# A change to a kernel

A Trainium2 kernel in raw Bass. Each change is traced through the code before it is run; then its result is given, and at the end why.

## The inputs

From the reference program:

~~~python
kernel_name = 'mk_macaron_d1_jaxref_r4_484ca6'
~~~

The reference program's inputs, by name, type and shape:

~~~text
L0_attn_x: float32 [32, 512, 256]
L0_attn_Wq: float32 [256, 256]
L0_attn_Wk: float32 [256, 256]
L0_attn_Wv: float32 [256, 256]
L0_attn_Wf: float32 [256, 256]
L0_attn_g_norm_w: float32 [64]
L0_attn_Wo: float32 [256, 256]
L0_ffn_m1: float32 [256, 64]
L0_ffn_m2: float32 [64, 16, 64]
L0_ffn_mb: float32 [16, 64]
L0_ffn_w1: float32 [256, 16, 64]
L0_ffn_w2: float32 [64, 16, 256]
L0_ffn_b2: float32 [256]
~~~

## The kernel

This version passes the check below. Parts that the changes do not touch are left out, as marked.

~~~python
from contextlib import ExitStack
import concourse.bass as bass
from concourse import mybir
P = 128
class Tile:
    def __init__(self, n0, base, tiles, i=None, unroll=2):
        self.n = n0 if i is None else i * unroll + n0
        self.row = self.n - base
        self.slot = n0 % 2
        self.half = n0 // 2 if i is None else i * (unroll // 2) + n0 // 2
        self.ring = n0 % 4
        self.chunk = (n0 - base) % 4
        self.quarter = n0 // 4 if i is None else i * (unroll // 4) + n0 // 4
        self.seq = (n0 - base) // 4 if i is None else i * (unroll // 4) + (n0 - base) // 4
        self.last = base + tiles
    def has(self, lag):
        return not isinstance(self.n, int) or 0 <= self.n - lag < self.last
def after(eng, sem, tile, lag=0):
    if tile.has(lag):
        eng.wait_ge(sem, tile.n + (1 - lag))
def after_dma(eng, sems, tile, lag=0):
    if tile.has(lag):
        eng.wait_ge(sems[tile.slot], tile.half * 16 + 16 * (1 - lag // 2))
def after_ring_dma(eng, sems, tile, lag=0):
    if tile.has(lag):
        back, ring = divmod(tile.ring - lag, 4)
        eng.wait_ge(sems[ring], tile.quarter * 16 + 16 * (1 + back))
class Phase:
    def __init__(self, stages, tiles, base, unroll, longest_lag, starts_at, opening=None, closing=None):
        self.stages = [(*entry, 0)[:3] for entry in stages]
        self.tiles, self.base, self.unroll, self.starts_at = tiles, base, unroll, starts_at
        self.opening, self.closing = opening, closing
        low = min(o for _, o, _ in self.stages)
        high = max(o for _, o, _ in self.stages)
        self.first, self.end = -high, tiles - low
        self.loop_from = -(-(longest_lag - low) // unroll) * unroll
        self.trips = (tiles - high - self.loop_from) // unroll
        self.loop_to = self.loop_from + self.trips * unroll
    def step(self, s, i=None):
        if s == self.first and self.opening:
            self.opening()
        for stage, offset, extra in self.stages:
            if i is not None or 0 <= s + offset < self.tiles + extra:
                stage(Tile(self.base + s + offset, self.base, self.tiles, i, self.unroll))
        if s == self.end - 1 and self.closing:
            self.closing()
def flow(eng, *phases):
    draining = []
    for phase in phases:
        filling = [(phase.starts_at + s, 1, phase, s) for s in range(phase.first, phase.loop_from)]
        for _, _, which, s in sorted(draining + filling, key=lambda e: e[:2]):
# ... lines 52 to 56 left out
    for _, _, which, s in draining:
        which.step(s)
def build(nc, a, out, tiles, d_model, d_ff, d2, d_low, heads):
    f32, f16, bf16 = mybir.dt.float32, mybir.dt.float16, mybir.dt.bfloat16
# ... lines 61 to 75 left out
    HD = d_model // heads
    PAIRS = d_model // P
# ... lines 78 to 82 left out
    with ctx:
        def sb(name, shape, dt=f32):
            return ctx.enter_context(nc.sbuf_tensor(name, shape, dt))
        def sem(name):
            return ctx.enter_context(nc.semaphore(name))
        def pair(name):
            return [sem(f"{name}0"), sem(f"{name}1")]
        def four(name):
            return [sem(f"{name}{r}") for r in range(4)]
        banks = ctx.enter_context(nc.psum_tensor("banks", [P, 8 * BANK], f32))
        def bank(first, count=1):
# ... lines 94 to 112 left out
        x_in = sb("x_in", [P, 2, d_model])
        x_res = sb("x_res", [P, 2, d_model])
        x_out = sb("x_out", [P, 2, d_model])
        step = sb("step", [P, GROUPS, d2 + 2], bf16)
        low_h1 = sb("low_h1", [P, 2, P], f16)
        low_hl = sb("low_hl", [P, 2, P], f16)
# ... lines 119 to 125 stand in the diff
        gates_out = sb("gates_out", [P, 2, 2, d_model])
        att_x_res = sb("att_x_res", [P, 2, d_model])
        att_x_out = sb("att_x_out", [P, 2, d_model])
        names = ["w1", "w2", "m1", "m2", "mb"]
        loaded = {n: sem(f"loaded_{n}") for n in names + ["b2", "wqkfv", "wo", "g"]}
        mb_rows_placed = sem("mb_rows_placed")
        ident_zeroed, ident_made = sem("ident_zeroed"), sem("ident_made")
        far_zeroed = sem("far_zeroed")
        consts_set, norm_consts_set = sem("consts_set"), sem("norm_consts_set")
        highs_made, lows_made = sem("highs_made"), sem("lows_made")
        mb_chain = sem("mb_chain")
        MASKS = 5 + P // HD
        masks_zeroed, masks_made, wo_scaled = sem("masks_zeroed"), sem("masks_made"), sem("wo_scaled")
        class Norm:
            def __init__(self, tag, x):
# ... lines 141 to 149 left out
                self.stats_made, self.moments_made = sem(f"{tag}_stats_made"), sem(f"{tag}_moments_made")
                self.var_eps_made, self.rstd_made = sem(f"{tag}_var_eps_made"), sem(f"{tag}_rstd_made")
                self.centred, self.normed = sem(f"{tag}_centred"), sem(f"{tag}_normed")
                self.turned = sem(f"{tag}_turned")
                self.high_made, self.low_made = sem(f"{tag}_xT_high_made"), sem(f"{tag}_xT_low_made")
            def load(self, sp, t, src_t):
                after(sp, self.centred, t, lag=2)
                sp.dma_start(self.x[:, t.slot], src_t[t.row]).then_inc(self.loaded[t.slot], 16)
# ... lines 158 to 169 left out
            def centre(self, pool, t):
                after(pool, self.moments_made, t)
                nc.gpsimd.tensor_tensor(self.var_eps[:, t.slot], self.moments[:, t.slot, 1:2], eps_col[:, 0:1],
                                        ALU.add).then_inc(self.var_eps_made, 1)
                after(pool, self.var_eps_made, t)
                nc.gpsimd.tensor_tensor(self.rstd[:, t.slot], self.var_eps[:, t.slot], minus_half[:, 0:1],
                                        ALU.pow).then_inc(self.rstd_made, 1)
                nc.gpsimd.tensor_tensor(self.xc[:, t.slot], self.x[:, t.slot],
                                        self.moments[:, t.slot, 0:1].broadcast_to([P, d_model]), ALU.subtract
                                        ).then_inc(self.centred, 1)
                after(pool, self.rstd_made, t)
                after(pool, self.centred, t)
                after(pool, self.turned, t, lag=2)
                nc.gpsimd.tensor_tensor(self.xn[:, t.slot], self.xc[:, t.slot],
                                        self.rstd[:, t.slot].broadcast_to([P, d_model]), ALU.mult
                                        ).then_inc(self.normed, 1)
            def turn(self, pe, t, xT_ps):
                after(pe, self.normed, t)
                after(pe, self.low_made, t, lag=1)
                for k in range(KD):
                    last = nc.tensor.transpose(xT_ps[:, k * P:(k + 1) * P], self.xn[:, t.slot, k * P:(k + 1) * P],
                                               ident32[:, :])
                last.then_inc(self.turned, 1)
# ... lines 193 to 197 left out
            def low(self, dve, t, xT_ps):
                after(dve, self.high_made, t)
                nc.vector.tensor_tensor(self.xT_hl[:, t.ring, 1], xT_ps.rearrange("p (k t) -> p k t", k=KD),
                                        self.xT_hl[:, t.ring, 0], ALU.subtract).then_inc(self.low_made, 1)
        norm = Norm("ffn", x_in)
        norm2 = Norm("att", x_out)
        with ExitStack() as staging:
# ... lines 205 to 248 left out
            def make_ffn_consts(pool):
# ... lines 250 to 261 left out
                nc.gpsimd.memset(eps_sum_col[:, :], EPS * HD).then_inc(norm_consts_set, 1)
# ... lines 263 to 266 left out
            def make_attention_consts(pool):
# ... lines 268 to 279 left out
                nc.gpsimd.tensor_tensor(tri_f[:, :], causal[:, :], half_f[:, :],
                                        ALU.subtract).then_inc(masks_made, 1)
# ... lines 282 to 289 left out
            def round_low_rank(act):
                nc.scalar.preload_act_table_set("natural_log_exp_and_others")
                act.wait_ge(loaded["m1"], 32)
                nc.scalar.activation(m1_hl[:, 0], m1_f[:, :, :], ACT.Copy, scale=S_LOW).then_inc(highs_made, 1)
                act.wait_ge(loaded["m2"], 32)
                nc.scalar.activation(m2_high2[:, :], m2_f[:, :], ACT.Copy, scale=S_LOW).then_inc(highs_made, 1)
            def round_up(act):
                act.wait_ge(loaded["w1"], 16)
                nc.scalar.activation(w1_hl[:, 0], w1_f[:, :, :], ACT.Copy, scale=S_UP).then_inc(highs_made, 1)
            def round_down(act):
                act.wait_ge(loaded["w2"], 32)
                nc.scalar.activation(w2_hl[:, 0], w2_f[:, :, :], ACT.Copy, scale=S_DOWN).then_inc(highs_made, 1)
                act.wait_ge(loaded["b2"], 16)
                nc.scalar.activation(half_b2[:, :], b2_f[:, :], ACT.Copy, scale=0.5).then_inc(highs_made, 1)
            def round_attention(act):
                act.wait_ge(loaded["wqkfv"], 64)
                nc.scalar.activation(wqkfv_hl[:, 0], wqkfv_f[:, :, :, :].rearrange("p k n d -> p k (n d)"),
                                     ACT.Copy, scale=S_ATT).then_inc(highs_made, 1)
                act.wait_ge(wo_scaled, 1)
                nc.scalar.activation(wo_hl[:, 0], wo_f[:, :, :], ACT.Copy, scale=S_ATT).then_inc(highs_made, 1)
# ... lines 310 to 313 left out
            def rest_of_low_rank_in(dve):
                dve.wait_ge(highs_made, 1)
                nc.vector.scalar_tensor_tensor(m1_hl[:, 1], m1_f[:, :, :], S_LOW, m1_hl[:, 0],
                                               ALU.mult, ALU.subtract).then_inc(lows_made, 1)
            def first_parts_of_bias(dve):
# ... lines 319 to 321 left out
                nc.vector.scalar_tensor_tensor(mb_rest[:, 0], mb_f[:, :], S_LOW, mb_parts[:, 0],
                                               ALU.mult, ALU.subtract).then_inc(mb_chain, 1)
# ... lines 324 to 334 left out
            def rest_of_up(dve):
                dve.wait_ge(highs_made, 3)
                nc.vector.scalar_tensor_tensor(w1_hl[:, 1], w1_f[:, :, :], S_UP, w1_hl[:, 0],
                                               ALU.mult, ALU.subtract).then_inc(lows_made, 1)
            def rest_of_down(dve):
                dve.wait_ge(highs_made, 4)
                nc.vector.scalar_tensor_tensor(w2_hl[:, 1], w2_f[:, :, :], S_DOWN, w2_hl[:, 0],
                                               ALU.mult, ALU.subtract).then_inc(lows_made, 1)
# ... lines 343 to 347 left out
            def rest_of_attention(dve):
                dve.wait_ge(highs_made, 6)
                nc.vector.scalar_tensor_tensor(wqkfv_hl[:, 1],
                                               wqkfv_f[:, :, :, :].rearrange("p k n d -> p k (n d)"), S_ATT,
                                               wqkfv_hl[:, 0], ALU.mult, ALU.subtract).then_inc(lows_made, 1)
                dve.wait_ge(highs_made, 7)
                nc.vector.scalar_tensor_tensor(wo_hl[:, 1], wo_f[:, :, :], S_ATT, wo_hl[:, 0],
                                               ALU.mult, ALU.subtract).then_inc(lows_made, 1)
        def three(dst, left, right, blocks):
            last = None
            for k in range(blocks):
                for lp, rp in ((0, 0), (0, 1), (1, 0)):
                    last = nc.tensor.matmul(dst, left(lp, k), right(rp, k), start=(k == 0 and lp == rp),
# ... lines 361 to 367 left out
        def ffn_phase(src, dst, base, starts_at, low_ps, res_ps, xT_ps, x1T_ps=None, projected=None):
# ... lines 369 to 371 left out
            D = d_model
# ... lines 373 to 376 left out
            def is_first(t):
                return isinstance(t.n, int) and t.row == 0
            def on_sync(sp):
                def load_residual(t):
                    after(sp, out_made, t, lag=2)
                    sp.dma_start(x_res[:, t.slot], src_t[t.row]).then_inc(res_loaded[t.slot], 16)
                def store(t):
# ... lines 384 to 392 stand in the diff
                def begin():
                    if in_first:
                        load_low_rank_in(sp)
# ... lines 396 to 398 left out
                def finish_stores():
                    for s in range(2):
                        if in_first:
                            sp.wait_ge(qkvf_stored[s], 16 * tiles // 2)
                            sp.wait_ge(gates_stored[s], 16 * tiles // 2)
                        sp.wait_ge(out_stored[s], 16 * (base + tiles) // 2)
                if in_first:
# ... lines 406 to 412 stand in the diff
                return Phase(stages, tiles, base, UNROLL, LONGEST_LAG, starts_at, begin, finish_stores)
            def on_gpsimd(pool):
                def add_bias(t):
# ... lines 416 to 420 left out
                stages = [(add_bias, -1), (lambda t: norm.centre(pool, t), 4)]
                def gate_low(t):
                    after(pool, S["gate_high"], t)
# ... lines 424 to 431 stand in the diff
                return Phase(stages, tiles, base, UNROLL, LONGEST_LAG, starts_at)
            def on_scalar(act):
                def mid_high(t):
# ... lines 435 to 438 left out
                def low_high(t):
                    after(act, low_done, t)
                    after(act, logits_done, t, lag=2)
                    nc.scalar.activation(low_hl[:, t.slot], low_ps, ACT.Copy).then_inc(low_high_made, 1)
                    nc.scalar.activation(low_h1[0:d_low, t.slot], low_ps[0:d_low, :],
                                         ACT.Copy).then_inc(low_h1_made, 1)
                def swish(t):
                    nc.scalar.preload_act_table_set("silu_and_others")
                    after(act, qk_projected, t)
# ... lines 448 to 456 stand in the diff
                                         ).then_inc(S["gate_exp"], 1)
                    after(act, S["gate_exp"], t)
                    after(act, S["gate_logsig"], t, lag=2)
                    nc.scalar.activation(lnone[:, t.slot], absgate[:, t.slot], ACT.Ln, bias=1.0
                                         ).then_inc(S["gate_ln"], 1)
                def gate_high(t):
                    after(act, S["gate_logsig"], t)
                    after_dma(act, gates_stored, t, lag=2)
                    nc.scalar.activation(gates_out[:, t.slot, 1], logsig[:, t.slot], ACT.Exp, scale=GATE)
                    nc.scalar.activation(halves_of(gates_out[:, t.slot])[:, 0], logsig[:, t.slot], ACT.Copy
                                         ).then_inc(S["gate_high"], 1)
                def scale_vf(t):
# ... lines 469 to 481 stand in the diff
                return Phase([(low_high, 2), high, (mid_high, 0)], tiles, base, UNROLL, LONGEST_LAG, starts_at)
            def on_vector(dve):
                groups = runmax[:, :].rearrange("p (g d) -> p g d", g=GROUPS)
# ... lines 485 to 503 left out
                def mid_low(t):
                    after(dve, mid_high_made, t)
                    nc.vector.scalar_tensor_tensor(midT_hl[:, t.slot, 1], mid_ps[t.slot], 0.0,
                                                   midT_hl[:, t.slot, 0], ALU.max,
                                                   ALU.subtract).then_inc(mid_low_made, 1)
                def low_low(t):
                    after(dve, low_high_made, t)
                    nc.vector.tensor_tensor(low_hl[d_low:P, t.slot], low_ps[d_low:P, :],
                                            low_hl[d_low:P, t.slot], ALU.subtract).then_inc(low_low_made, 1)
# ... lines 513 to 521 left out
                def low_of_x1(t):
                    after(dve, norm.stats_made, t, lag=-7)
                    after(dve, norm2.stats_made, t, lag=-1)
                    norm2.low(dve, t, x1T_ps)
# ... lines 526 to 532 stand in the diff
                              (lambda t: norm2.stats(dve, t, out_made), -2), (low_of_x1, -3),
                              (lambda t: norm.aggregate(dve, t), 4), (lambda t: norm2.aggregate(dve, t), -2),
                              (first_only(rest_of_low_rank_in, dve), 4), (first_only(first_parts_of_bias, dve), 4),
                              (lambda t: norm.low(dve, t, xT_ps), 3), (first_only(rest_of_low_rank_out, dve), 3),
# ... lines 537 to 541 left out
                stages = [(finish, -2), (lambda t: norm.stats(dve, t), 4), (low_low, 2), (first_max, 1),
# ... lines 543 to 545 left out
            def on_tensor(pe):
# ... lines 547 to 558 left out
                def turn_x1(t):
                    after(pe, runmax_made, t, lag=-3)
                    norm2.turn(pe, t, x1T_ps)
                def mask_logits(t):
                    if is_first(t) and in_first:
                        pe.wait_ge(highs_made, 2)
                        pe.wait_ge(lows_made, 2)
                        pe.wait_ge(mb_rows_placed, 16)
# ... lines 567 to 572 stand in the diff
                    after(pe, runmax_made, t, lag=1)
                    if in_first:
                        after(pe, norm.low_made, t, lag=-2)
                        after(pe, norm2.low_made, t, lag=4)
                    for c in range(2):
                        cols = slice(c * BANK, (c + 1) * BANK)
                        nc.tensor.matmul(logits_ps[:, cols], low_hl[:, t.slot], m2_high2[:, cols],
                                         start=True, stop=False)
                        last = nc.tensor.matmul(logits_ps[:, cols], low_h1[:, t.slot], m2_low_mb[:, cols],
                                                start=False, stop=True)
                    last.then_inc(logits_done, 1)
                def up(t):
# ... lines 585 to 589 left out
                    elif isinstance(t.n, int) and t.row == 1 and not in_first:
                        pe.wait_ge(S["logit_made"], tiles)
                        pe.wait_ge(S["decay_col_made"], tiles // CHUNKS * (CHUNKS - 1))
# ... lines 593 to 603 left out
                def pick(t):
# ... lines 605 to 607 left out
                    for c in range(KF):
                        cols = slice(c * P, (c + 1) * P)
                        last = nc.tensor.matmul(mid_ps[t.slot][:, cols], unpicked[:, t.slot, cols],
                                                far_ident[:, :], start=False, stop=True,
                                                skip_group_check=True)
                    last.then_inc(mid_picked, 1)
# ... lines 614 to 639 left out
                def project_qk(t):
# ... lines 641 to 646 left out
                    three(qkvf_ps[:, D:2 * D], lambda p, k: x1T[:, t.ring, p, k],
                          lambda p, k: wqkfv_hl[:, p, k, D:2 * D], KD).then_inc(qk_projected, 1)
                def project_vf(t):
# ... lines 650 to 654 left out
                    three(qkvf_ps[:, :], lambda p, k: norm2.xT_hl[:, t.ring, p, k],
                          lambda p, k: wqkfv_hl[:, p, k, 2 * D:4 * D], KD).then_inc(vf_projected, 1)
                if in_first:
                    stages = [(turn_x, 3), (turn_x1, -3), (up, 0), (pick, 0), (project_vf, -5), (low_rank, 2), (mask_logits, 1),
                              (project_qk, -5), (down, -1)]
                else:
                    stages = [(mask_logits, 1), (low_rank, 2), (up, 0), (pick, 0), (turn_x, 3), (down, -1)]
                return Phase(stages, tiles, base, UNROLL, LONGEST_LAG, starts_at)
            return on_sync, on_gpsimd, on_scalar, on_vector, on_tensor
        def attention_phase(src, projected, dst, starts_at):
# ... lines 665 to 667 left out
            D = d_model
            fb = sb
            bank_G, bank_T, bank_state, bank_pair = bank(0), bank(1), bank(2), bank(3, 2)
            bank_logits, bank_PtT, bank_o = bank(5), bank(6), bank(7)
            L_ps, col_ps = bank_logits[:, 0:D], bank_logits[:, D:D + PAIRS]
            o_ps, out_ps = bank_o[:, 0:D], bank_o[:, D:2 * D]
# ... lines 674 to 680 stand in the diff
            expnG = fb("expnG", [P, 2, D])
            decay_rows = fb("decay_rows", [P, 4, D])
# ... lines 683 to 689 stand in the diff
            minus_top = fb("minus_top", [P, 2, heads])
            prob = fb("prob", [P, 2, D])
            total = fb("total", [P, 2, heads])
            inv_total = fb("inv_total", [P, 2, heads])
            Pt = fb("Pt", [P, 2, D])
            state = fb("state", [P, 2, 2, PAIRS, P])
            state_sum = fb("state_sum", [P, 2, PAIRS, P])
# ... lines 697 to 708 left out
            def pairs_of(ap):
                return ap.rearrange("p (a c) -> p a c", a=PAIRS)
# ... lines 711 to 714 left out
            def after_chunk(eng, sem, t, counted, lag=0):
                chunk = (t.chunk - lag) % CHUNKS
                if chunk in counted and t.has(lag):
                    seq = t.seq + (t.chunk - lag) // CHUNKS
                    eng.wait_ge(sem, seq * len(counted) + chunk - counted[0] + 1)
            def after_last_chunk(eng, sem, t, counted, lag):
                if (t.chunk - lag) % CHUNKS not in counted:
                    lag += 1
                after_chunk(eng, sem, t, counted, lag)
            def on_sync(sp):
                def load_gates(t):
                    after(sp, S["St_made"], t, lag=4)
                    sp.dma_start(gates[:, t.ring], gates_by_tile[t.row]).then_inc(gates_loaded[t.ring], 16)
                def load_mixed(t):
                    if t.chunk:
                        after_chunk(sp, S["decay_col_done"], t, LATER, lag=4)
                        sp.dma_start(mixed[:, t.ring], mixed_rows[t.row - 1, :, 0:1]
                                     ).then_inc(mixed_loaded[t.ring], 16)
                def load_qkv(t):
                    after(sp, S["o_done"], t, lag=4)
                    sp.dma_start(qkv[:, t.ring], projected[t.row]).then_inc(qkv_loaded[t.ring], 16)
                def load_residual(t):
                    after(sp, S["att_res_added"], t, lag=2)
                    sp.dma_start(x_res[:, t.slot], src_t[t.row]).then_inc(res_loaded[t.slot], 16)
                def store(t):
                    after(sp, S["att_res_added"], t)
                    sp.dma_start(dst_t[t.row], x_out[:, t.slot]).then_inc(att_stored[t.slot], 16)
                def begin():
                    for s in range(2):
                        sp.wait_ge(qkvf_stored[s], 16 * 16)
# ... lines 745 to 782 left out
            def on_scalar(act):
                def exp_sums(t):
# ... lines 785 to 789 left out
                    nc.scalar.activation(expG[:, t.ring], G_ps, ACT.Exp).then_inc(S["expG_made"], 1)
                    if t.chunk:
                        after_chunk(act, S["decay_own_made"], t, LATER, lag=4)
                        nc.scalar.activation(decay_rows[:, t.ring], decay_ps, ACT.Exp
                                             ).then_inc(S["decay_rows_made"], 1)
                        after_chunk(act, S["decay_col_done"], t, LATER)
                        after_chunk(act, S["Hv_made"], t, LATER, lag=4)
                        nc.scalar.activation(decay_col[:, t.ring], col_ps, ACT.Exp
                                             ).then_inc(S["decay_col_made"], 1)
# ... lines 799 to 807 stand in the diff
                    after(act, S["inv_total_made"], t, lag=2)
                    for h in range(heads):
                        cols = slice(h * HD, (h + 1) * HD)
                        last = nc.scalar.activation(prob[:, t.slot, cols], logit[:, t.slot, cols], ACT.Exp,
                                                    bias=minus_top[:, t.slot, h:h + 1],
                                                    accum_out=total[:, t.slot, h:h + 1])
                    last.then_inc(S["prob_made"], 1)
                def evacuate_PtT(t):
                    after(act, S["PtT_done"], t)
                    after(act, S["o_done"], t, lag=2)
                    nc.scalar.activation(PtT[:, t.slot], pairs_of(PtT_ps), ACT.Copy).then_inc(S["PtT_made"], 1)
# ... lines 819 to 831 left out
            def on_vector(dve):
                def make_St(t):
# ... lines 834 to 836 left out
                    nc.vector.scalar_tensor_tensor(St[:, t.ring], gates[:, t.ring, 1], 1.0, expnG[:, t.slot],
                                                   ALU.subtract, ALU.mult, reverse0=True
                                                   ).then_inc(S["St_made"], 1)
                def mask_AB(t):
# ... lines 841 to 843 left out
                    which = slice(0 if has_A else 1, 2 if has_B else 1)
                    count = which.stop - which.start
                    after(dve, S["A_done"], t)
                    after(dve, S["B_done"], t, lag=2)
                    after(dve, S["L_done"], t, lag=2)
                    after(dve, S["o_done"], t, lag=4)
                    nc.vector.tensor_tensor(
                        masked[:, t.slot, :, which].rearrange("p z b (a t) -> p z (b a) t", a=PAIRS),
                        pair_ps[:, :, which].rearrange("p z b (a t) -> p z (b a) t", a=PAIRS),
# ... lines 853 to 858 stand in the diff
                    after(dve, S["prob_made"], t, lag=2)
                    nc.vector.scalar_tensor_tensor(logit[:, t.slot], L_ps, QK_SCALE,
                                                   expG[:, t.ring], ALU.mult, ALU.mult
# ... lines 862 to 889 left out
                def decay_Hv(t):
                    if t.chunk:
# ... lines 892 to 894 left out
                        for a in range(PAIRS):
                            last = nc.vector.scalar_tensor_tensor(
                                state[:, t.slot, 1, a], state_sum[:, 1, a], decay_col[:, t.ring, a:a + 1],
                                own_head[:, :], ALU.mult, ALU.mult)
                        last.then_inc(S["Hv_made"], 1)
                def divide_o(t):
# ... lines 901 to 906 left out
                def sum_squares(t):
# ... lines 908 to 910 left out
                def o_low(t):
                    after(dve, S["o_high_made"], t)
                    nc.vector.tensor_tensor(oT[:, t.slot, 1], pairs_of(oT_ps), oT[:, t.slot, 0],
                                            ALU.subtract).then_inc(S["o_low_made"], 1)
                def finish(t):
                    after(dve, S["proj_done"], t)
                    after_dma(dve, res_loaded, t)
                    after_dma(dve, att_stored, t, lag=2)
# ... lines 919 to 925 stand in the diff
            def on_tensor(pe):
                def is_first(t):
                    return isinstance(t.n, int) and t.n == 0
                def transpose_kSt(t):
                    if is_first(t):
                        pe.wait_ge(runmax_made, tiles)
                        pe.wait_ge(norm.low_made, tiles)
# ... lines 933 to 963 stand in the diff
                        if t.chunk:
                            nc.tensor.matmul(dst[:, a * P:(a + 1) * P], left[:, a],
                                             state[:, t.slot, which, a], start=True, stop=True)
                        for z in range(2):
                            at = a * P + z * HD
                            last = nc.tensor.matmul(dst[:, at:at + HD], inner[:, z, a * P:(a + 1) * P],
                                                    right[:, at:at + HD], start=(t.chunk == 0),
                                                    stop=True,
                                                    skip_group_check=True)
                    last.then_inc(done, 1)
# ... lines 974 to 979 left out
                def read_out(t):
                    if is_first(t):
                        pe.wait_ge(swish_made, tiles)
# ... lines 983 to 987 left out
                def update_states(t):
                    if t.chunk < CHUNKS - 1:
                        if is_first(t):
                            pe.wait_ge(norm2.low_made, tiles)
                        after_last_chunk(pe, S["state_sum_made"], t, EARLIER, lag=1)
                        k, v = qkv[:, t.ring, 1], qkv[:, t.ring, 2]
                        for n, (left, right) in enumerate(((k, St[:, t.ring]), (St[:, t.ring], v))):
                            for a in range(PAIRS):
                                cols = slice(a * P, (a + 1) * P)
                                at = (n * PAIRS + a) * P
                                last = nc.tensor.matmul(bank_state[:, at:at + P], left[:, cols], right[:, cols],
                                                        start=True, stop=True)
                        last.then_inc(S["update_done"], 1)
                def log_gate_sums(t):
# ... lines 1002 to 1008 left out
                    for part in range(2):
                        last = nc.tensor.matmul(G_ps, ramp16[:, :], now[:, part],
                                                start=(part == 0), stop=(part == 1))
                    if t.chunk:
                        after_ring_dma(pe, mixed_loaded, t)
                        between = halves_of(mixed[:, t.ring])
                        for part in range(2):
                            last = nc.tensor.matmul(decay_ps, ones16[:, :], between[:, part],
                                                    start=(part == 0), stop=(part == 1))
                    last.then_inc(S["G_done"], 1)
                    if t.chunk:
                        after(pe, S["logit_made"], t, lag=2)
                        after_last_chunk(pe, S["decay_col_made"], t, LATER, lag=1)
                        for a in range(PAIRS):
                            for part in range(2):
                                last = nc.tensor.matmul(col_ps[:, a:a + 1],
                                                        between[:, part, a * P:(a + 1) * P], ones16[:, 0:1],
                                                        start=(part == 0), stop=(part == 1))
                        last.then_inc(S["decay_col_done"], 1)
# ... lines 1028 to 1036 left out
                def transpose_o(t):
# ... lines 1038 to 1040 left out
                    for a in range(PAIRS):
                        last = nc.tensor.transpose(oT_ps[:, a * P:(a + 1) * P], o_norm[:, t.slot, a * P:(a + 1) * P],
                                                   ident32[:, :])
                    last.then_inc(S["o_turned"], 1)
                def transpose_Pt(t):
# ... lines 1046 to 1048 left out
                    for a in range(PAIRS):
                        last = nc.tensor.transpose(PtT_ps[:, a * P:(a + 1) * P], Pt[:, t.slot, a * P:(a + 1) * P],
                                                   ident32[:, :])
                    last.then_inc(S["PtT_done"], 1)
                return Phase([(transpose_kSt, 1), (logits, 0), (products_A, 1),
# ... lines 1054 to 1056 left out
            return on_sync, on_gpsimd, on_scalar, on_vector, on_tensor
        res_loaded, out_stored, att_stored = pair("res_loaded"), pair("out_stored"), pair("att_stored")
        qk_projected, vf_projected = sem("qk_projected"), sem("vf_projected")
# ... lines 1060 to 1071 stand in the diff
            "o_done", "o_raw_made", "o_sq_made", "o_sum_made", "o_sum_eps_made", "o_rms_made",
            "o_norm_made", "o_turned", "o_high_made", "o_low_made",
            "proj_done", "att_res_added")}
        low_done, low_high_made = sem("low_done"), sem("low_high_made")
        low_h1_made, low_low_made = sem("low_h1_made"), sem("low_low_made")
        logits_done, runmax_made, step_made = sem("logits_done"), sem("runmax_made"), sem("step_made")
        unpicked_made, mid_picked = sem("unpicked_made"), sem("mid_picked")
        mid_high_made, mid_low_made = sem("mid_high_made"), sem("mid_low_made")
# ... lines 1080 to 1086 stand in the diff
        SECOND_AT = ATTENTION_AT + tiles + 3
        sync_1, gpsimd_1, scalar_1, vector_1, tensor_1 = ffn_phase(
            a["x"], x1, 0, 0, bank(0)[:, d_model:d_model + P], bank(0)[:, 0:d_model],
            bank(1)[:, 0:d_model], bank(2)[:, 0:d_model], projected)
        sync_2, gpsimd_2, scalar_2, vector_2, tensor_2 = attention_phase(x1, projected, x2, ATTENTION_AT)
        sync_3, gpsimd_3, scalar_3, vector_3, tensor_3 = ffn_phase(
            x2, out, tiles, SECOND_AT, bank(0)[:, 0:P], bank(7)[:, 0:d_model], bank(0)[:, d_model:2 * d_model])
# ... lines 1094 to 1114 left out
def kernel(**inputs):
# ... lines 1116 to 1128 left out
    tokens, d_model = arrays["in_L0_attn_x"].shape
# ... lines 1130 to 1135 left out
~~~

## The check

Each version is built for the chip and then run in the instruction-level simulator with its race detector on. The run must end, and the outputs must be finite and agree with the reference within bounds. A version can fail by a data race, a semaphore race, a deadlock, NaN or inf, wrong values, a read of memory that it has not written, or a refusal by the build. The simulator fills memory that was never written with NaN and refuses most reads of bytes that still belong to an earlier tile.

## Change 1, to the kernel above

~~~diff
--- before.py
+++ after.py
@@ -119,7 +119,7 @@
         runmax = sb("runmax", [P, d_ff])
         unpicked = sb("unpicked", [P, 2, d_ff], bf16)
         midT_hl = sb("midT_hl", [P, 2, 2, KF, P], f16)
-        qkvf_out = sb("qkvf_out", [P, 2, 4, d_model])
+        qkvf_out = sb("qkvf_out", [P, 2, 5, d_model])
         absgate = sb("absgate", [P, 2, d_model])
         lnone = sb("lnone", [P, 2, d_model])
         logsig = sb("logsig", [P, 2, d_model])
@@ -384,9 +384,8 @@
                     after(sp, out_made, t)
                     sp.dma_start(dst_t[t.row], x_out[:, t.slot]).then_inc(out_stored[t.slot], 16)
                 def store_projected(t):
-                    after(sp, vf_scaled, t)
-                    after(sp, swish_made, t)
-                    sp.dma_start(projected[t.row], qkvf_out[:, t.slot, 0:3]).then_inc(qkvf_stored[t.slot], 16)
+                    after(sp, q_low_made, t)
+                    sp.dma_start(projected[t.row], qkvf_out[:, t.slot, 0:4]).then_inc(qkvf_stored[t.slot], 16)
                 def store_gates(t):
                     after(sp, S["gate_low"], t)
                     sp.dma_start(gates_by_tile[t.row], gates_out[:, t.slot]).then_inc(gates_stored[t.slot], 16)
@@ -406,7 +405,7 @@
                     stages = [(lambda t: norm.load(sp, t, src_t), 5), (first_only(load_up, sp), 5),
                               (load_residual, 0), (store, -2),
                               (first_only(load_down, sp), 3), (first_only(load_attention, sp), 2),
-                              (store_projected, -6),
+                              (store_projected, -7),
                               (store_gates, -8)]
                 else:
                     stages = [(lambda t: norm.load(sp, t, src_t), 5), (load_residual, 0), (store, -2)]
@@ -424,8 +423,13 @@
                     high_low = halves_of(gates_out[:, t.slot])
                     nc.gpsimd.tensor_tensor(high_low[:, 1], logsig[:, t.slot], high_low[:, 0], ALU.subtract
                                             ).then_inc(S["gate_low"], 1)
+                def q_low(t):
+                    after(pool, q_high_made, t)
+                    q_hl = halves_of(qkvf_out[:, t.slot, 3:4])
+                    nc.gpsimd.tensor_tensor(q_hl[:, 1], qkvf_out[:, t.slot, 0], q_hl[:, 0], ALU.subtract
+                                            ).then_inc(q_low_made, 1)
                 if in_first:
-                    stages += [(lambda t: norm2.centre(pool, t), -2), (gate_low, -7),
+                    stages += [(lambda t: norm2.centre(pool, t), -2), (q_low, -6), (gate_low, -7),
                                (first_only(make_attention_consts, pool), 0)]
                     return Phase(stages, tiles, base, UNROLL, LONGEST_LAG, starts_at,
                                  lambda: make_ffn_consts(pool))
@@ -448,9 +452,13 @@
                     nc.scalar.activation(qkvf_out[:, t.slot, 0:2], qkvf_ps[:, :].rearrange("p (n d) -> p n d", n=2),
                                          ACT.Silu, scale=1.0 / S_ATT).then_inc(swish_made, 1)
                     nc.scalar.preload_act_table_set("natural_log_exp_and_others")
+                def q_high(t):
+                    after(act, swish_made, t)
+                    nc.scalar.activation(halves_of(qkvf_out[:, t.slot, 3:4])[:, 0], qkvf_out[:, t.slot, 0], ACT.Copy
+                                         ).then_inc(q_high_made, 1)
                 def gate_softplus(t):
                     after(act, vf_scaled, t)
-                    nc.scalar.activation(absgate[:, t.slot], qkvf_out[:, t.slot, 3], ACT.Abs
+                    nc.scalar.activation(absgate[:, t.slot], qkvf_out[:, t.slot, 4], ACT.Abs
                                          ).then_inc(S["gate_abs"], 1)
                     after(act, S["gate_abs"], t)
                     nc.scalar.activation(absgate[:, t.slot], absgate[:, t.slot], ACT.Exp, scale=-1.0
@@ -469,13 +477,13 @@
                     after(act, vf_projected, t)
                     after_dma(act, qkvf_stored, t, lag=2)
                     after(act, S["gate_logsig"], t, lag=2)
-                    nc.scalar.activation(qkvf_out[:, t.slot, 2:4], qkvf_ps[:, :].rearrange("p (n d) -> p n d", n=2),
+                    nc.scalar.activation(qkvf_out[:, t.slot, 2:5:2], qkvf_ps[:, :].rearrange("p (n d) -> p n d", n=2),
                                          ACT.Copy, scale=1.0 / S_ATT).then_inc(vf_scaled, 1)
                 high = (lambda t: norm.high(act, t, xT_ps, mid_picked), 3)
                 if in_first:
                     stages = [high, (first_only(round_up, act), 3), (lambda t: norm2.high(act, t, x1T_ps, qk_projected), -3),
                               (mid_high, 0), (scale_vf, -5), (low_high, 2), (first_only(round_down, act), 2),
-                              (swish, -5), (gate_softplus, -5), (gate_high, -6),
+                              (swish, -5), (q_high, -5), (gate_softplus, -5), (gate_high, -6),
                               (first_only(round_attention, act), -1)]
                     return Phase(stages, tiles, base, UNROLL, LONGEST_LAG, starts_at,
                                  lambda: round_low_rank(act))
@@ -526,7 +534,7 @@
                 def gate_logsig(t):
                     after(dve, S["gate_ln"], t)
                     after(dve, S["gate_low"], t, lag=2)
-                    nc.vector.scalar_tensor_tensor(logsig[:, t.slot], qkvf_out[:, t.slot, 3], 0.0, lnone[:, t.slot],
+                    nc.vector.scalar_tensor_tensor(logsig[:, t.slot], qkvf_out[:, t.slot, 4], 0.0, lnone[:, t.slot],
                                                    ALU.min, ALU.subtract).then_inc(S["gate_logsig"], 1)
                 if in_first:
                     stages = [(finish, -2), (gate_logsig, -6), (lambda t: norm.stats(dve, t), 4),
@@ -567,6 +575,7 @@
                         pe.wait_ge(consts_set, 3)
                     elif is_first(t):
                         pe.wait_ge(S["T_made"], tiles)
+                        pe.wait_ge(S["k_low_made"], tiles)
                         pe.wait_ge(S["state_sum_made"], tiles // CHUNKS * (CHUNKS - 1))
                     after(pe, low_low_made, t)
                     after(pe, low_h1_made, t)
@@ -674,7 +683,7 @@
             PtT_ps, oT_ps = bank_PtT[:, 0:D], bank_PtT[:, D:2 * D]
             G_ps, decay_ps = bank_G[:, 0:D], bank_G[:, D:2 * D]
             pair_ps = bank_pair[:, :].rearrange("p (z b c) -> p z b c", z=2, b=2)
-            qkv = fb("qkv", [P, 4, 3, D])
+            qkv = fb("qkv", [P, 4, 4, D])
             gates = fb("gates", [P, 4, 2, D])
             mixed = fb("mixed", [P, 4, 1, D])
             expG = fb("expG", [P, 4, D])
@@ -683,7 +692,8 @@
             decay_own = fb("decay_own", [P, 4, D])
             decay_col = fb("decay_col", [P, 4, PAIRS])
             St = fb("St", [P, 4, D])
-            kT_StT = fb("kT_StT", [P, 4, 2, PAIRS, P])
+            kT_hl = fb("kT_hl", [P, 2, 2, PAIRS, P], f16)
+            StT = fb("StT", [P, 4, PAIRS, P])
             PtT = fb("PtT", [P, 2, PAIRS, P])
             masked = fb("masked", [P, 2, 2, 2, PAIRS * P])
             logit = fb("logit", [P, 2, D])
@@ -799,9 +809,11 @@
                 def evacuate_T(t):
                     after(act, S["T_done"], t)
                     after(act, S["B_done"], t, lag=4)
-                    nc.scalar.activation(kT_StT[:, t.ring],
-                                         bank_T[:, :].rearrange("p (n a t) -> p n a t", n=2, a=PAIRS),
-                                         ACT.Copy).then_inc(S["T_made"], 1)
+                    nc.scalar.activation(StT[:, t.ring], pairs_of(bank_T[:, D:2 * D]), ACT.Copy
+                                         ).then_inc(S["T_made"], 1)
+                    after(act, S["A_done"], t, lag=2)
+                    nc.scalar.activation(kT_hl[:, t.slot, 0], pairs_of(bank_T[:, 0:D]), ACT.Copy
+                                         ).then_inc(S["k_high_made"], 1)
                 def softmax_exp(t):
                     after(act, S["minus_top_made"], t)
                     after(act, S["Pt_made"], t, lag=2)
@@ -853,6 +865,10 @@
                         causal[:, :].rearrange("p (z b t) -> p z b t", z=1, b=1
                                                ).broadcast_to([P, 2, count * PAIRS, P]),
                         ALU.mult).then_inc(S["AB_masked"], 1)
+                def k_low(t):
+                    after(dve, S["k_high_made"], t)
+                    nc.vector.tensor_tensor(kT_hl[:, t.slot, 1], pairs_of(bank_T[:, 0:D]), kT_hl[:, t.slot, 0],
+                                            ALU.subtract).then_inc(S["k_low_made"], 1)
                 def scale_logits(t):
                     after(dve, S["L_done"], t)
                     after(dve, S["expG_made"], t)
@@ -919,7 +935,7 @@
                     nc.vector.scalar_tensor_tensor(x_out[:, t.slot], out_ps, HD ** 0.5 / S_ATT,
                                                    x_res[:, t.slot], ALU.mult, ALU.add
                                                    ).then_inc(S["att_res_added"], 1)
-                return Phase([(divide_o, -2), (decay_Hv, 0), (sum_squares, -2), (scale_logits, 0),
+                return Phase([(divide_o, -2), (decay_Hv, 0), (k_low, 1), (sum_squares, -2), (scale_logits, 0),
                                (mask_AB, 1, 2), (finish, -4), (add_states, 0), (decay_Hk, 1), (o_low, -3),
                                (invert_totals, 0), (make_St, 2)],
                              tiles, base, UNROLL, LONGEST_LAG, starts_at)
@@ -933,31 +949,35 @@
                     after_ring_dma(pe, qkv_loaded, t)
                     after(pe, S["St_made"], t)
                     after(pe, S["T_made"], t, lag=1)
+                    after(pe, S["k_low_made"], t, lag=1)
                     for n, rows in enumerate((qkv[:, t.ring, 1], St[:, t.ring])):
                         for a in range(PAIRS):
                             at = (n * PAIRS + a) * P
                             last = nc.tensor.transpose(bank_T[:, at:at + P], rows[:, a * P:(a + 1) * P],
                                                        ident32[:, :])
                     last.then_inc(S["T_done"], 1)
-                def head_products(which, left, right, done):
-                    for z in range(2):
-                        rows = slice(z * HD, (z + 1) * HD)
-                        for a in range(PAIRS):
-                            last = nc.tensor.matmul(pair_ps[:, z, which, a * P:(a + 1) * P],
-                                                    left(rows, a), right(rows, a), start=True, stop=True)
-                    last.then_inc(done, 1)
                 def products_A(t):
                     if is_first(t):
                         pe.wait_ge(mid_low_made, tiles)
-                    after(pe, S["T_made"], t)
+                    after(pe, S["k_low_made"], t)
                     after(pe, S["AB_masked"], t, lag=1)
-                    qT = pairs_of(qkv[:, t.ring, 0])
-                    head_products(0, lambda r, a: kT_StT[r, t.ring, 0, a], lambda r, a: qT[r, a], S["A_done"])
+                    qT = halves_of(qkv[:, t.ring, 3:4]).rearrange("p n (a t) -> p n a t", a=PAIRS)
+                    for a in range(PAIRS):
+                        for kp, qp in ((0, 0), (0, 1), (1, 0)):
+                            for z in range(2):
+                                rows = slice(z * HD, (z + 1) * HD)
+                                last = nc.tensor.matmul(pair_ps[:, z, 0, a * P:(a + 1) * P], kT_hl[rows, t.slot, kp, a],
+                                                        qT[rows, qp, a], start=(kp == qp), stop=(kp == 1))
+                    last.then_inc(S["A_done"], 1)
                 def products_B(t):
                     after(pe, S["PtT_made"], t)
                     pe.wait_ge(S["AB_masked"], t.n + 2)
-                    head_products(1, lambda r, a: kT_StT[r, t.ring, 1, a], lambda r, a: PtT[r, t.slot, a],
-                                  S["B_done"])
+                    for a in range(PAIRS):
+                        for z in range(2):
+                            rows = slice(z * HD, (z + 1) * HD)
+                            last = nc.tensor.matmul(pair_ps[:, z, 1, a * P:(a + 1) * P], StT[rows, t.ring, a],
+                                                    PtT[rows, t.slot, a], start=True, stop=True)
+                    last.then_inc(S["B_done"], 1)
                 def with_state(t, dst, left, which, made, inner, right, done):
                     after_chunk(pe, made, t, LATER)
                     for a in range(PAIRS):
@@ -1060,12 +1080,13 @@
         swish_made, vf_scaled = sem("swish_made"), sem("vf_scaled")
         qkvf_stored, qkvf_ps = pair("qkvf_stored"), bank(7)
         gates_stored = pair("gates_stored")
+        q_high_made, q_low_made = sem("q_high_made"), sem("q_low_made")
         def halves_of(gates):
             return gates[:, 0].bitcast(f16).rearrange("p (n d) -> p n d", n=2)
         S = {n: sem(n) for n in (
             "gate_abs", "gate_exp", "gate_ln", "gate_logsig", "gate_high", "gate_low",
             "G_done", "expG_made", "expnG_made", "decay_rows_made", "decay_own_made",
-            "decay_col_done", "decay_col_made", "St_made", "T_done", "T_made",
+            "decay_col_done", "decay_col_made", "St_made", "T_done", "T_made", "k_high_made", "k_low_made",
             "A_done", "B_done", "AB_masked", "L_done", "logit_made", "minus_top_made", "prob_made",
             "inv_total_made", "Pt_made", "PtT_done", "PtT_made",
             "update_done", "state_sum_made", "Hk_made", "Hv_made",
@@ -1080,7 +1101,7 @@
         res_done, res_biased, out_made = sem("res_done"), sem("res_biased"), sem("out_made")
         x1 = nc.dram_tensor("x1", [tiles * P, d_model], f32, kind="Internal").ap()
         x2 = nc.dram_tensor("x2", [tiles * P, d_model], f32, kind="Internal").ap()
-        projected = nc.dram_tensor("projected", [tiles, P, 3, d_model], f32, kind="Internal").ap()
+        projected = nc.dram_tensor("projected", [tiles, P, 4, d_model], f32, kind="Internal").ap()
         gates_d = nc.dram_tensor("gates_d", [tiles * P, 2, d_model], f32, kind="Internal").ap()
         gates_by_tile = gates_d.rearrange("(t p) n d -> t p n d", p=P)
         ATTENTION_AT = tiles + 3
~~~

### Trace

**1. Inventory, in diff order.**
- `qkvf_out` grows from 4 to 5 parts per slot. Its parts become q, k, v, q halves and f.
- `store_projected` waits only for `q_low_made`, stores parts 0:4, and moves from -6 to -7.
- New Pool stage `q_low` at -6 increments `q_low_made`.
- New ScalarE stage `q_high` at -5; `gate_softplus` reads part 4.
- `scale_vf` writes parts 2:5:2; `gate_logsig` reads part 4.
- `mask_logits` (second FFN) gains a wait on `k_low_made`.
- `qkv` is [P,4,4,D]. `kT_StT` becomes `kT_hl` (f16, 2 slots) and `StT` (f32, ring of 4).
- `evacuate_T` splits in two; VectorE gains `k_low` at 1.
- - `transpose_kSt` (bank 1) gains a wait on `k_low_made`; `products_A` and `products_B` are rewritten on banks 3 and 4.
- Four semaphores are added; DRAM `projected` has 4 parts.

**2. Shapes of the projected row.** `2:5:2` on a dimension of 5 gives parts 2 and 4, two blocks matching `qkvf_ps` "p (n d)", n=2. So v goes to 2 and f to 4, and both readers of f use 4. `halves_of(qkvf_out[:, t.slot, 3:4])` takes `[:, 0]`, D floats seen as 2D f16, then [P,2,D]. `q_high` writes half 0 and `q_low` half 1, so part 3 is fully written before `0:4` is stored. `projected[t.row]` and `qkv[:, t.ring]` are both [P,4,D].

**3. Do the removed waits on `vf_scaled` and `swish_made` leave the store unordered?** The store waits `q_low_made`, `q_low` waits `q_high_made`, and `q_high` has `after(act, swish_made, t)`; q and k are covered. For v, the ScalarE list runs `scale_vf`, then `swish`, `q_high`, all at -5. The Trainium skill states that ScalarE's queue is strict FIFO and that engine-attached updates fire on completion. The first activation of `gate_high` has no increment of its own and is covered by the second in the same manner. So the completion of `q_high(t)` comes after that of `scale_vf(t)`. The v write is ordered by queue and increment.

**4. Slot reuse.** `scale_vf(t)` waits `qkvf_stored` with lag 2. For t=4, slot 0, half 2, the wait is 2·16+16·(1−1)=32, that is, stores 0 and 2. `swish(4)` and `q_high(4)` issue behind it. `q_low(2)` had finished before store 2 was issued. f in part 4 is guarded by `gate_logsig`, lag 2, and `gate_softplus(2)` precedes that.

**5. Can the later store deadlock?** `scale_vf(t)` runs at ScalarE step t+5 and needs store t-2, now at SP step t+5. Take t=10: store 8 at SP step 15, behind `norm.load(20)`, `load_residual(15)` and `store(13)`.
- `norm.load(20)` needs `centred` for 18, Pool step 14.
- `load_residual(15)` and `store(13)` need `out_made` for 13, at the head of VectorE step 15; its `down(13)` is at PE step 14.
- PE step 14 may need `vf_scaled` for 9, ScalarE step 14, which needs store 7 at SP step 14.
- Store 8 needs `q_low(8)` at Pool step 14, from `q_high(8)` at ScalarE step 13.

Every arrow goes to step 14 or earlier, or to an early point of step 15, and none reaches ScalarE past `scale_vf(10)`. No cycle. First trips have no lag wait, since `has(2)` is false for t=0 and 1.

**6. Phase boundary on SP.** Minimum offset stays -8 for SP and -7 for Pool, so `end` and `loop_from` do not move. `begin` waits `16 * 16` on each slot, 16 stores per slot, while `finish_stores` still waits for all at the last draining step. With the stores one step later, the begin wait is met only if 32 stores were issued by then. A 32-tile run would already need store 31 at step 37, after `begin` near 35 or sooner, so the passing code must have more tiles, and one step does not matter. The rest of `begin` is left out.

**7. `evacuate_T` and bank 1.** The first activation reads columns D:2D, the second 0:D; `k_low(t)` waits `k_high_made`, so VectorE reads bank 1 only after both ScalarE reads. The next transposes wait `T_made` and `k_low_made` at lag 1: for t=1, both ≥1. ScalarE touches the bank again only after `T_done(1)`. In the second FFN, `mask_logits` waits both counts at `tiles`. No bank conflict is left.

**8. `kT_hl` slots and `StT`.** `k_high(t)` waits `A_done` lag 2; for t=2 the wait is 1, tile 0. `k_low(2)` follows `k_high(2)`, so half 1 is covered too. `StT` ring 4 keeps `B_done` lag 4. `products_B(t)` reads `StT` without a `T_made` wait, but `products_A(t)` earlier on PE waited `k_low_made`, which follows `k_high_made`, issued behind the `StT` write on the FIFO ScalarE.

**9. Accumulation in `products_A`.** `bank_pair` is `bank(3, 2)` and `pair_ps` splits it as "p (z b c)", z=2 outermost; `z` therefore picks bank 3 or 4. For each a, the order is (0,0) start on both banks, (0,1) add, (1,0) stop. The Trainium skill says a starting matmul clears written bits over its whole bank; here a=1 starts only after a=0 has stopped, and B's finished data is not erased. Row tiles 0-63 and 64-127 write different banks, so the row-tile collision does not arise. Columns of B are rewritten with start only.

**10. Values.** kh·qh + kh·ql + kl·qh drops only low·low. Both operands are f16 and contract the same 64 rows; `qT` splits (a t) as the f32 view did. `StT` and `PtT` stay f32. The subtraction on VectorE has one PSUM input; the Pool one uses SBUF only.

**11. Does `k_low` create a cycle on VectorE?** PE step s: `transpose_kSt(s+1)`, `logits(s)`, `products_A(s+1)`. The last now waits `k_low(s+1)`, behind `divide_o(s-2)` and `decay_Hv(s)` in VectorE step s. If `read_out(s-2)` came after `products_A(s+1)` in PE step s, the two would lock. That offset is left out. `products_B(u)` needs `AB_masked` for u+1, VectorE step u, and `mask_AB(u+2)` at step u+1 needs `B_done(u)`; so B runs by step u+1 and `read_out(u)` can close that step at offset -1. `divide_o` at the head of its list fits that. `mask_AB(s+1)` comes after `k_low(s+1)`, so its `A_done` is reachable. Not proved, but nothing printed shows a cycle.

**12. Space.** `qkvf_out` +2 KiB, `qkv` +4 KiB, `kT_StT` 8 KiB replaced by 2+4: net +4 KiB per partition. The total cannot be formed. Four more semaphores face the 256 on the core, of which some are reserved.

**13. Weighing.** No printed line gives a race, a bad shape or an unwritten read. The riskiest new access is VectorE's read of bank 1 in `k_low`, closed by `after(pe, self...)`-style lag, precisely `after(pe, S["k_low_made"], t, lag=1)`. Residual risk is the deadlock of step 11, then space. The forecast is a pass.

Verdict before the run: it passes the check (chance of passing: 77 in 100).

### Result

The version passed the check. It also gave the right result on a Trainium2 chip.

## Why change 1 passed

A near version failed with a data race:

~~~text
PsumBankConflict: PSUM bank conflict (core 0): DVE READ(banks) and the earlier Activation READ(banks) both use PSUM bank 1, partitions 0-31, and nothing orders them: the earlier instruction is Activation instruction #1657 and engine DVE is only synchronized with Activation instructions through #1656.
Prior Instruction I-2815 : ACT Activation out=[dt.float32@StT_set:[[1024, 128], [1, 256]]] in=[dt.float32@banks_set+768:[[4096, 128], [1, 256]], 0, 1, 0] func=ActivationFunctionType.Copy  update:S[T_made]++1
[cut]
~~~

From that version to this one:

~~~diff
--- before.py
+++ after.py
@@ -810,9 +810,9 @@
                     after(act, S["T_done"], t)
                     after(act, S["B_done"], t, lag=4)
+                    nc.scalar.activation(StT[:, t.ring], pairs_of(bank_T[:, D:2 * D]), ACT.Copy
+                                         ).then_inc(S["T_made"], 1)
                     after(act, S["A_done"], t, lag=2)
                     nc.scalar.activation(kT_hl[:, t.slot, 0], pairs_of(bank_T[:, 0:D]), ACT.Copy
                                          ).then_inc(S["k_high_made"], 1)
-                    nc.scalar.activation(StT[:, t.ring], pairs_of(bank_T[:, D:2 * D]), ACT.Copy
-                                         ).then_inc(S["T_made"], 1)
                 def softmax_exp(t):
                     after(act, S["minus_top_made"], t)
~~~

The version holds because of the order inside `evacuate_T`. Its first activation copies `bank_T[:, D:2 * D]` to `StT`, and the second copies `bank_T[:, 0:D]` to `kT_hl` and increments `k_high_made`. VectorE's `k_low` reads bank 1 after `after(dve, S["k_high_made"], t)`. The Trainium skill's PSUM page calls ScalarE's queue strict FIFO and says engine-attached updates fire on completion, so that one wait covers both ScalarE reads.

The near version made the `kT_hl` copy first. The same wait then released VectorE while the `StT` copy could still be reading bank 1. The message fits: the earlier read is Activation #1657, output `StT_set`, input `banks_set+768` (bank 1, second half), update `T_made`, and DVE is synchronized only through #1656, likely the `kT_hl` copy. The DVE instruction is not named; likely `k_low`. Disjoint columns do not help: the rule, from the message and the PSUM page, is that two engines may not use one bank and quadrant unordered, reads included.

Next tile's transposes are held back by `after(pe, S["T_made"], t, lag=1)` and `after(pe, S["k_low_made"], t, lag=1)`.

The trace in hindsight. Step 7 decided it: the `StT` copy precedes the `kT_hl` copy, and `k_low` waits for the second. One incomplete step: step 13 says the bank 1 read in `k_low` is "closed by `after(pe, self...)`-style lag", precisely the PE wait on `k_low_made`. That wait only holds the next tile's transposes; against ScalarE the read is closed by `after(dve, S["k_high_made"], t)` with the copy order. Step 6 guesses at the tile count, and step 11 rests on left-out stage offsets for `read_out`. The pass settles the doubts over deadlock and space in steps 11 and 12 for this build; the stated chip result gives right values too.

To carry over. When one PSUM evacuation is split into two instructions and another engine then reads a bank and quadrant that both of them read, check that a semaphore it waits on is incremented by the last of them in queue order, even if the columns differ.
